# A change to a kernel

A Trainium2 kernel in raw Bass for eight cores. Each change is traced through the code before it is run; then its result is given, and at the end why.

## The inputs

The reference program's inputs, by name, type and shape, before any split over the cores:

~~~text
x: float32 [2, 2048, 512]
ctx_768: float32 [2, 77, 384]
L0_xattn_norm_g: float32 [512]
L0_xattn_norm_b: float32 [512]
L0_xattn_tnorm_g: float32 [384]
L0_xattn_tnorm_b: float32 [384]
L0_xattn_Wq: float32 [512, 512]
L0_xattn_bq: float32 [512]
L0_xattn_Wk: float32 [384, 512]
L0_xattn_bk: float32 [512]
L0_xattn_Wv: float32 [384, 512]
L0_xattn_bv: float32 [512]
L0_ffn_U1: float32 [512, 128]
L0_ffn_V1: float32 [128, 2048]
L0_ffn_b1: float32 [2048]
L0_ffn_U2: float32 [2048, 128]
L0_ffn_V2: float32 [128, 512]
L0_ffn_b2: float32 [512]
~~~

## The kernel

This version passes the check below.

~~~python
from contextlib import ExitStack
import numpy as np
import concourse.bass as bass
from concourse import mybir
ALU = mybir.AluOpType
ACT = mybir.ActivationFunctionType
AX = mybir.AxisListType
F32 = mybir.dt.float32
F32R = mybir.dt.float32r
P = 128
CORES = 8
EPS = 1e-5
HEADS = 16
DMA = 16
VECS = (("ng", 4), ("nb", 4), ("tg", 3), ("tb", 3), ("bq", 4), ("bk", 4), ("b1", 16))
def xattn_ffn(nc, x, ctx, vecs, rows, Wq, Wk, Wv, U1, V1, U2, V2, out):
    TB, D = x.shape
    N, L = ctx.shape
    F = V1.shape[1]
    RANK = V2.shape[0]
    HD = D // HEADS
    DC, LC, FC, TT = D // P, L // P, F // P, TB // P
    J = P // HD
    G = HEADS // J
    VW = HD + 1
    HH = HEADS // 2
    DH = D // 2
    TH = TB // 2
    PAIRS = HEADS // 2
    SCALE = float(HD) ** -0.5
    RING = 3
    assert TB == 512 and D == 512 and RANK == P and J == 4 and DC == G
    with ExitStack() as stack:
        def sb(name, shape, dt=F32):
            return stack.enter_context(nc.sbuf_tensor(name, shape, dt))
        def sem(name):
            return stack.enter_context(nc.semaphore(name))
        xs = sb("xs", [P, TT, D])
        xn = sb("xn", [P, TT, D])
        x1 = sb("x1", [P, TT, D])
        xt = sb("xt", [P, DC, TB])
        x1t = sb("x1t", [P, DC, TB])
        wq = sb("wq", [P, G, DC * P])
        wk = sb("wk", [P, LC, D])
        wv = sb("wv", [P, LC, D])
        u1 = sb("u1", [P, DC, RANK])
        u1_chunks = sb("u1_chunks", [P, RANK])
        v1 = sb("v1", [P, F])
        u2 = sb("u2", [P, FC, RANK])
        v2 = sb("v2", [P, D])
        q = sb("q", [P, G, TB])
        kf = sb("kf", [P, G, N])
        kbd = sb("kbd", [P, G, J * N])
        c_raw = sb("c_raw", [N, L])
        c_nrm = sb("c_nrm", [N, L])
        c_t = sb("c_t", [P, LC, N])
        vs = sb("vs", [N, HEADS, VW])
        w = sb("w", [N, 2, HEADS, TH])
        yt = sb("yt", [P, TT, DH])
        dg = sb("dg", [P, TT, P])
        mid = sb("mid", [P, TB])
        mid2 = sb("mid2", [P, TB])
        h = sb("h", [P, FC, TH])
        row_v = sb("row_v", [N, D])
        row_o = sb("row_o", [P, D])
        vec = sb("vec", [P, sum(n for _, n in VECS)])
        ident = sb("ident", [P, P])
        ident_r = sb("ident_r", [P, P], F32R)
        mhalf = sb("mhalf", [P, 1])
        inv_d = sb("inv_d", [P, 1])
        bks = sb("bks", [P, G])
        table = sb("table", [P, 1])
        mneg = sb("mneg", [P, TT, HEADS], F32R)
        rinv = sb("rinv", [P, TT, 2, HH])
        cst = sb("cst", [N, 6]); cmv = sb("cmv", [N, 2]); cvar = sb("cvar", [N, 1]); crs = sb("crs", [N, 1])
        st1 = sb("st1", [P, TT, 6]); mv1 = sb("mv1", [P, TT, 2]); var1 = sb("var1", [P, TT])
        rs1 = sb("rs1", [P, TT]); nmr1 = sb("nmr1", [P, TT])
        st2 = sb("st2", [P, TT, 2, 6]); mv2 = sb("mv2", [P, TT, 2]); var2 = sb("var2", [P, TT]); rs2 = sb("rs2", [P, TT])
        x1b = xn
        xo = xs
        col, at = {}, 0
        for name, n in VECS:
            col[name] = vec[:, at:at + n]
            at += n
        bank = [stack.enter_context(nc.psum_tensor(f"bank{i}", [P, 512], F32)) for i in range(8)]
        ctx_bank, key_bank, val_bank, mean_bank = bank[5], bank[4], bank[6], bank[5]
        turn_bank = [bank[0:2], bank[4:6]]
        q_bank = [[bank[6], bank[7], bank[6], bank[7]], [bank[7], bank[6], bank[7], bank[6]]]
        max_bank = bank[2:4]
        sc_bank = bank[0:2]
        pv_bank = [[bank[4:6], bank[6:8]], [bank[2:4], bank[4:6]]]
        back_bank = [bank[6:8], bank[2:4]]
        p_bank = [bank[6], bank[4]]
        h_bank = [bank[7], bank[0], bank[1]]
        u2_bank = [bank[6], bank[5]]
        out_bank = [bank[2], bank[3], bank[4], bank[6]]
        ctx_in = sem("ctx_in"); vec_in = sem("vec_in"); rowv_in = sem("rowv_in"); rowo_in = sem("rowo_in")
        x_in = [sem(f"x_in{t}") for t in range(TT)]
        wq_in = [sem(f"wq_in{g}") for g in range(G)]
        wk_in = [sem(f"wk_in{c}") for c in range(LC)]
        wv_in = sem("wv_in"); u1_in = sem("u1_in"); v1_in = sem("v1_in"); u2_in = sem("u2_in"); v2_in = sem("v2_in")
        out_done = sem("out_done")
        consts = sem("consts"); ident_done = sem("ident_done"); identr_done = sem("identr_done"); zeroed = sem("zeroed")
        ctx_step = sem("ctx_step"); ctx_rstd = sem("ctx_rstd"); ctx_norm = sem("ctx_norm")
        ct_full = sem("ct_full"); ct_done = sem("ct_done")
        st1_step = sem("st1_step"); ln1_var = sem("ln1_var"); ln1_rstd = sem("ln1_rstd"); ln1_nmr = sem("ln1_nmr")
        norm_act = sem("norm_act"); norm_dve = sem("norm_dve")
        xt_full = sem("xt_full"); xt_act = sem("xt_act"); xt_dve = sem("xt_dve")
        k_full = sem("k_full"); bks_done = sem("bks_done"); kf_done = sem("kf_done"); kbd_done = sem("kbd_done")
        kbd_pool = sem("kbd_pool")
        v_full = sem("v_full"); v_done = sem("v_done")
        u1_sum = sem("u1_sum"); mean_full = sem("mean_full"); u1_done = sem("u1_done")
        q_full = sem("q_full"); q_done = sem("q_done")
        max_full = sem("max_full"); max_done = sem("max_done")
        sc_full = sem("sc_full"); exp_done = sem("exp_done")
        pv_full = sem("pv_full"); rinv_done = sem("rinv_done"); div_done = sem("div_done")
        x1_done = sem("x1_done"); st2_done = sem("st2_done"); ln2_step = sem("ln2_step")
        ln2_var = sem("ln2_var"); ln2_rstd = sem("ln2_rstd"); dg_done = sem("dg_done")
        back_full = sem("back_full"); x1t_act = sem("x1t_act"); x1t_dve = sem("x1t_dve")
        p_full = sem("p_full"); mid_done = sem("mid_done")
        h_full = sem("h_full"); gelu_done = sem("gelu_done"); h_used = sem("h_used");
        mid2_done = sem("mid2_done"); x1b_done = sem("x1b_done"); out_full = sem("out_full"); out_sum = sem("out_sum")
        def half_cols(half):
            return slice(TH * half, TH * (half + 1))
        block = stack.enter_context(nc.Block())
        @block.sync
        def _(sp):
            sp.dma_start(c_raw[:], ctx).then_inc(ctx_in, DMA)
            for t in range(2):
                sp.dma_start(xs[:, t, :], x[P * t:P * (t + 1), :]).then_inc(x_in[t], DMA)
            sp.dma_start(vec[:], vecs).then_inc(vec_in, DMA)
            for c in range(LC):
                sp.dma_start(wk[:, c, :], Wk[:, c, :]).then_inc(wk_in[c], DMA)
            for g in range(G):
                sp.dma_start(wq[:, g, :], Wq[g]).then_inc(wq_in[g], DMA)
            for t in range(2, TT):
                sp.dma_start(xs[:, t, :], x[P * t:P * (t + 1), :]).then_inc(x_in[t], DMA)
            sp.dma_start(wv[:], Wv).then_inc(wv_in, DMA)
            sp.dma_start(row_v[:], rows[:, 0:D].to_broadcast([N, D])).then_inc(rowv_in, DMA)
            sp.dma_start(u1[:], U1).then_inc(u1_in, DMA)
            sp.dma_start(v1[:], V1).then_inc(v1_in, DMA)
            sp.dma_start(u2[:], U2).then_inc(u2_in, DMA)
            sp.dma_start(v2[:], V2).then_inc(v2_in, DMA)
            sp.dma_start(row_o[:], rows[:, D:2 * D].to_broadcast([P, D])).then_inc(rowo_in, DMA)
            for t in range(TT):
                sp.wait_ge(out_sum, t + 1)
                sp.dma_start(out[P * t:P * (t + 1), :], xo[:, t, :]).then_inc(out_done, DMA)
            sp.wait_ge(out_done, DMA * TT)
        @block.tensor
        def _(pe):
            def warm_up(n):
                for _ in range(n):
                    pe.matmul(key_bank[:, 0:P], ident[:], ident[:], start=True, stop=True)
            def turn(t):
                half, i = divmod(t, 2)
                if t % 2:
                    pe.wait_ge(norm_dve, half + 1)
                else:
                    pe.wait_ge(norm_act, half + 1)
                if t == 2:
                    pe.wait_ge(ct_done, LC)
                    pe.wait_ge(kf_done, 1)
                for c in range(DC):
                    o = turn_bank[half][c // 2]
                    at = TH * (c % 2) + P * i
                    mm = pe.transpose(o[:, at:at + P], xn[:, t, P * c:P * (c + 1)], ident[:])
                    if i == 1 and c % 2 == 1:
                        mm.then_inc(xt_full, 1)
            def keys():
                for c in range(LC):
                    pe.wait_ge(wk_in[c], DMA)
                    pe.wait_ge(ct_done, c + 1)
                    for g in range(G):
                        mm = pe.matmul(key_bank[:, N * g:N * (g + 1)], wk[:, c, P * g:P * (g + 1)], c_t[:, c, :],
                                       start=(c == 0 and g == 0), stop=(c == LC - 1 and g == G - 1))
                mm.then_inc(k_full, 1)
            def values():
                pe.wait_ge(wv_in, DMA)
                pe.wait_ge(q_done, G)
                for c in range(LC):
                    mm = pe.matmul(val_bank[0:N, :], c_t[:, c, :], wv[:, c, :], start=(c == 0), stop=(c == LC - 1))
                mm.then_inc(v_full, 1)
            def mean_u1():
                pe.wait_ge(u1_sum, 1)
                pe.wait_ge(xt_dve, 4)
                pe.matmul(mean_bank[:, 0:RANK], inv_d[:].to_broadcast([P, P]), u1_chunks[:], start=True,
                          stop=True).then_inc(mean_full, 1)
            def project_q(half, g):
                o = q_bank[half][g]
                n = G * half + g
                if half == 0:
                    pe.wait_ge(wq_in[g], DMA)
                if half == 1 and g == 1:
                    pe.wait_ge(v_done, 1)
                if n >= 2:
                    pe.wait_ge(q_done, n - 1)
                for i, c in enumerate((0, 2, 1, 3)):
                    if g == 0:
                        pe.wait_ge(xt_dve if c >= 2 else xt_act, 2 * half + i // 2 + 1)
                    mm = pe.matmul(o[:, 0:TH], wq[:, g, P * c:P * (c + 1)], xt[:, c, half_cols(half)],
                                   start=(i == 0), stop=(i == DC - 1))
                mm.then_inc(q_full, 1)
            def max_pass(half, g):
                for i in range(2):
                    s, t = 2 * (G * half + g) + i, 2 * half + i
                    if i == 0:
                        pe.wait_ge(q_done, G * half + g + 1)
                    if s == 0:
                        pe.wait_ge(kbd_done, 2)
                        pe.wait_ge(kbd_pool, 2)
                    if s >= 2:
                        pe.wait_ge(max_done, s - 1)
                    pe.matmul(max_bank[s % 2][:, 0:J * N], q[:, g, P * t:P * (t + 1)], kbd[:, g, :],
                              start=True, stop=True).then_inc(max_full, 1)
            def scores(half, pair):
                n = PAIRS * half + pair
                o = sc_bank[n % 2]
                if n >= 2:
                    pe.wait_ge(exp_done, n - 1)
                g = 2 * pair // J
                pe.wait_ge(max_done, 2 * (G * half + g) + 2)
                if n == 0:
                    pe.wait_ge(identr_done, 1)
                for i in range(2):
                    j = 2 * (pair % 2) + i
                    hd = 2 * pair + i
                    pe.matmul(o[0:N, TH * i:TH * (i + 1)], kbd[:, g, N * j:N * (j + 1)], q[:, g, half_cols(half)],
                              start=True, stop=False)
                    for k in range(2):
                        at = TH * i + P * k
                        mm = pe.matmul(o[0:N, at:at + P], mneg[:, 2 * half + k, hd:hd + 1].to_broadcast([P, N]),
                                       ident_r[:], start=False, stop=(k == 1))
                mm.then_inc(sc_full, 1)
            def weights_values(half, heads):
                for hd in heads:
                    hh, i = divmod(hd, HH)
                    if hd % 2 == 0:
                        pe.wait_ge(exp_done, PAIRS * half + hd // 2 + 1)
                    if half == 0 and hd == 0:
                        pe.wait_ge(v_done, 1)
                        pe.wait_ge(u1_done, 1)
                    if half == 0 and hd == HH:
                        pe.wait_ge(q_done, 2 * G)
                    if half == 1 and hd == 0:
                        pe.wait_ge(max_done, 4 * G)
                    if half == 1 and hd == HH:
                        pe.wait_ge(div_done, 2)
                    for k in range(2):
                        mm = pe.matmul(pv_bank[half][hh][k][:, VW * i:VW * (i + 1)],
                                       w[:, half, hd, P * k:P * (k + 1)], vs[:, hd, :], start=True, stop=True)
                        if i == HH - 1:
                            mm.then_inc(pv_full, 1)
            def turn_back(half):
                pe.wait_ge(div_done, 4 if half == 0 else 8)
                for b in range(2):
                    for k in range(2):
                        t = 2 * half + k
                        pe.wait_ge(dg_done, t + 1)
                        for c in (2 * b, 2 * b + 1):
                            at = TH * (c % 2) + P * k
                            mm = pe.matmul(back_bank[half][b][:, at:at + P], x1[:, t, P * c:P * (c + 1)], dg[:, t, :],
                                           start=True, stop=True)
                    mm.then_inc(back_full, 1)
            def down1(half):
                for i, c in enumerate((0, 1, 2, 3)):
                    if c % 2 == 0:
                        pe.wait_ge(x1t_dve if c >= 2 else x1t_act, half + 1)
                    mm = pe.matmul(p_bank[half][:, 0:TH], u1[:, c, :], x1t[:, c, half_cols(half)],
                                   start=(i == 0), stop=(i == DC - 1))
                mm.then_inc(p_full, 1)
            def hidden(half, f):
                n = FC * half + f
                if f == 0:
                    pe.wait_ge(mid_done, half + 1)
                if n == 0:
                    pe.wait_ge(v1_in, DMA)
                    pe.wait_ge(x1t_dve, 1)
                if n == 1:
                    pe.wait_ge(exp_done, 2 * PAIRS)
                if n >= RING:
                    pe.wait_ge(gelu_done, n + 1 - RING)
                pe.matmul(h_bank[n % RING][:, 0:TH], v1[:, P * f:P * (f + 1)], mid[:, half_cols(half)],
                          start=True, stop=True).then_inc(h_full, 1)
            def down2(half, f):
                n = FC * half + f
                pe.wait_ge(gelu_done, n + 1)
                if n == 0:
                    pe.wait_ge(u2_in, DMA)
                pe.matmul(u2_bank[half][:, 0:TH], u2[:, f, :], h[:, f, :], start=(f == 0),
                          stop=(f == FC - 1)).then_inc(h_used, 1)
            def up2(half):
                pe.wait_ge(mid2_done, half + 1)
                if half == 0:
                    pe.wait_ge(v2_in, DMA)
                    pe.wait_ge(x1t_act, 2)
                    pe.wait_ge(x1t_dve, 2)
                for t in (2 * half, 2 * half + 1):
                    pe.matmul(out_bank[t][:], mid2[:, P * t:P * (t + 1)], v2[:], start=True,
                              stop=True).then_inc(out_full, 1)
            pe.wait_ge(ident_done, 1)
            warm_up(9)
            pe.wait_ge(ctx_norm, 1)
            for c in range(LC):
                mm = pe.transpose(ctx_bank[:, N * c:N * (c + 1)], c_nrm[:, P * c:P * (c + 1)], ident[0:N, 0:N])
            mm.then_inc(ct_full, 1)
            warm_up(6)
            turn(0)
            turn(1)
            keys()
            project_q(0, 0)
            project_q(0, 1)
            max_pass(0, 0)
            project_q(0, 2)
            max_pass(0, 1)
            scores(0, 0)
            project_q(0, 3)
            scores(0, 1)
            max_pass(0, 2)
            scores(0, 2)
            scores(0, 3)
            turn(2)
            max_pass(0, 3)
            scores(0, 4)
            turn(3)
            scores(0, 5)
            values()
            scores(0, 6)
            project_q(1, 0)
            scores(0, 7)
            project_q(1, 1)
            max_pass(1, 0)
            project_q(1, 2)
            max_pass(1, 1)
            project_q(1, 3)
            mean_u1()
            max_pass(1, 2)
            scores(1, 0)
            weights_values(0, range(0, 4))
            max_pass(1, 3)
            scores(1, 1)
            weights_values(0, range(4, 8))
            scores(1, 2)
            weights_values(0, range(8, 12))
            scores(1, 3)
            weights_values(0, range(12, 16))
            for pair in range(4, PAIRS):
                scores(1, pair)
                weights_values(1, range(2 * pair - 8, 2 * pair - 6))
            turn_back(0)
            weights_values(1, range(8, 12))
            down1(0)
            weights_values(1, range(12, 16))
            for f in range(RING):
                hidden(0, f)
            for f in range(FC):
                down2(0, f)
                if f == 7:
                    turn_back(1)
                if f == 10:
                    down1(1)
                if f + RING < FC:
                    hidden(0, f + RING)
                else:
                    hidden(1, f + RING - FC)
            for f in range(FC):
                down2(1, f)
                if f == 3:
                    up2(0)
                if f + RING < FC:
                    hidden(1, f + RING)
            up2(1)
        @block.scalar
        def _(act):
            def normalise(t):
                act.wait_ge(ln1_nmr, t // 2 + 1)
                act.activation(xn[:, t, :], xs[:, t, :], ACT.Identity, bias=nmr1[:, t:t + 1],
                               scale=rs1[:, t:t + 1]).then_inc(norm_act, 1)
            def turned(half):
                act.wait_ge(xt_full, 2 * half + 1)
                for c in range(2):
                    act.activation(xt[:, c, half_cols(half)], turn_bank[half][0][:, TH * c:TH * (c + 1)], ACT.Identity,
                                   bias=col["nb"][:, c:c + 1], scale=col["ng"][:, c:c + 1]).then_inc(xt_act, 1)
            def query(half, g):
                act.wait_ge(q_full, G * half + g + 1)
                act.activation(q[:, g, half_cols(half)], q_bank[half][g][:, 0:TH], ACT.Identity,
                               bias=col["bq"][:, g:g + 1]).then_inc(q_done, 1)
            def exponent(half, pair):
                n = PAIRS * half + pair
                act.wait_ge(sc_full, n + 1)
                act.activation(w[:, half, 2 * pair:2 * pair + 2, :].rearrange("n a t -> n (a t)"),
                               sc_bank[n % 2][0:N, :], ACT.Exp).then_inc(exp_done, 1)
            def gelu(half, f):
                n = FC * half + f
                act.wait_ge(h_full, n + 1)
                if half:
                    act.wait_ge(h_used, f + 1)
                act.activation(h[:, f, :], h_bank[n % RING][:, 0:TH], ACT.Gelu_apprx_tanh,
                               bias=col["b1"][:, f:f + 1]).then_inc(gelu_done, 1)
            def turned_back(half):
                act.wait_ge(back_full, 2 * half + 1)
                act.activation(x1t[:, 0:2, half_cols(half)],
                               back_bank[half][0][:].rearrange("p (c t) -> p c t", c=2), ACT.Copy).then_inc(x1t_act, 1)
            act.wait_ge(consts, 1)
            act.activation(table[:], mhalf[:], ACT.Exp)
            act.wait_ge(vec_in, DMA)
            act.wait_ge(ct_full, 1)
            for c in range(LC):
                act.activation(c_t[:, c, :], ctx_bank[:, N * c:N * (c + 1)], ACT.Identity, bias=col["tb"][:, c:c + 1],
                               scale=col["tg"][:, c:c + 1]).then_inc(ct_done, 1)
            normalise(0)
            turned(0)
            query(0, 0)
            query(0, 1)
            query(0, 2)
            exponent(0, 0)
            query(0, 3)
            normalise(2)
            for pair in range(1, 5):
                exponent(0, pair)
            turned(1)
            exponent(0, 5)
            exponent(0, 6)
            query(1, 0)
            exponent(0, 7)
            for g in range(1, G):
                query(1, g)
            for pair in range(PAIRS):
                exponent(1, pair)
            act.activation(table[:], mhalf[:], ACT.Gelu_apprx_tanh)
            turned_back(0)
            for f in range(FC):
                if f == 8:
                    turned_back(1)
                gelu(0, f)
            for f in range(FC):
                gelu(1, f)
        @block.vector
        def _(dve):
            def stats1(t):
                dve.wait_ge(x_in[t], DMA)
                dve.bn_stats(st1[:, t, :], xs[:, t, :]).then_inc(st1_step, 1)
                dve.wait_ge(st1_step, 2 * t + 1)
                dve.bn_aggr(mv1[:, t, :], st1[:, t, :]).then_inc(st1_step, 1)
                dve.wait_ge(st1_step, 2 * t + 2)
                dve.tensor_scalar(var1[:, t:t + 1], mv1[:, t, 1:2], 1.0 + EPS, EPS * EPS, ALU.mult,
                                  ALU.add).then_inc(ln1_var, 1)
            def shift1(t):
                dve.wait_ge(ln1_rstd, t + 1)
                dve.scalar_tensor_tensor(out=nmr1[:, t:t + 1], in0=mv1[:, t, 0:1], scalar=-1.0, in1=rs1[:, t:t + 1],
                                         op0=ALU.mult, op1=ALU.mult).then_inc(ln1_nmr, 1)
            def normalise(t):
                dve.wait_ge(ln1_rstd, t + 1)
                dve.tensor_scalar(xn[:, t, :], xs[:, t, :], mv1[:, t, 0:1], rs1[:, t:t + 1], ALU.subtract,
                                  ALU.mult).then_inc(norm_dve, 1)
            def turned(half):
                dve.wait_ge(xt_full, 2 * half + 2)
                for c in range(2, DC):
                    dve.tensor_scalar(xt[:, c, half_cols(half)], turn_bank[half][1][:, TH * (c - 2):TH * (c - 1)],
                                      col["ng"][:, c:c + 1], col["nb"][:, c:c + 1], ALU.mult, ALU.add).then_inc(xt_dve, 1)
            def reduce_max(half, g):
                for i in range(2):
                    s, t = 2 * (G * half + g) + i, 2 * half + i
                    dve.wait_ge(max_full, s + 1)
                    dve.tensor_reduce(mneg[:, t, J * g:J * (g + 1)],
                                      max_bank[s % 2][:, 0:J * N].rearrange("p (j n) -> p j n", j=J), AX.X, ALU.max,
                                      negate=True).then_inc(max_done, 1)
            def attended(half, hh):
                n = 2 * (2 * half + hh)
                cols = slice(DH * hh, DH * (hh + 1))
                for k in range(2):
                    b = pv_bank[half][hh][k][:, 0:HH * VW].rearrange("p (h w) -> p h w", w=VW)
                    dve.wait_ge(pv_full, n + k + 1)
                    dve.reciprocal(rinv[:, 2 * half + k, hh, :], b[:, :, HD]).then_inc(rinv_done, 1)
                for k in range(2):
                    t = 2 * half + k
                    b = pv_bank[half][hh][k][:, 0:HH * VW].rearrange("p (h w) -> p h w", w=VW)
                    dve.wait_ge(rinv_done, n + k + 1)
                    if hh:
                        dve.wait_ge(x1_done, n - 2 + k + 1)
                    dve.tensor_tensor(yt[:, t, :].rearrange("p (h d) -> p h d", d=HD), b[:, :, 0:HD],
                                      rinv[:, t, hh, :].unsqueeze(2).to_broadcast([P, HH, HD]), ALU.mult).then_inc(div_done, 1)
                for k in range(2):
                    t = 2 * half + k
                    dve.wait_ge(div_done, n + k + 1)
                    dve.tensor_tensor(x1[:, t, cols], xs[:, t, cols], yt[:, t, :], ALU.add).then_inc(x1_done, 1)
                for k in range(2):
                    t = 2 * half + k
                    dve.wait_ge(x1_done, n + k + 1)
                    dve.bn_stats(st2[:, t, hh, :], x1[:, t, cols]).then_inc(st2_done, 1)
            def variance2(half):
                two = slice(2 * half, 2 * half + 2)
                dve.wait_ge(st2_done, 4 * half + 4)
                for t in (2 * half, 2 * half + 1):
                    ins = dve.bn_aggr(mv2[:, t, :], st2[:, t, :, :])
                ins.then_inc(ln2_step, 1)
                dve.wait_ge(ln2_step, half + 1)
                dve.tensor_scalar(var2[:, two], mv2[:, two, 1], EPS, None, ALU.add).then_inc(ln2_var, 1)
            def diagonal(half):
                dve.wait_ge(ln2_rstd, half + 1)
                for t in (2 * half, 2 * half + 1):
                    dve.tensor_scalar(dg[:, t, :], ident[:], rs2[:, t:t + 1], None, ALU.mult).then_inc(dg_done, 1)
            def turned_back(half):
                dve.wait_ge(back_full, 2 * half + 2)
                dve.tensor_copy(x1t[:, 2:4, half_cols(half)],
                                back_bank[half][1][:].rearrange("p (c t) -> p c t", c=2)).then_inc(x1t_dve, 1)
            def middle(half):
                dve.wait_ge(p_full, half + 1)
                dve.tensor_copy(mid[:, half_cols(half)], p_bank[half][:, 0:TH]).then_inc(mid_done, 1)
            def middle2(half):
                dve.wait_ge(h_used, FC * (half + 1))
                dve.tensor_copy(mid2[:, half_cols(half)], u2_bank[half][:, 0:TH]).then_inc(mid2_done, 1)
            def result(t):
                dve.wait_ge(x1b_done, t + 1)
                dve.wait_ge(out_full, t + 1)
                dve.tensor_tensor(xo[:, t, :], out_bank[t][:], x1b[:, t, :], ALU.add).then_inc(out_sum, 1)
            dve.wait_ge(ctx_in, DMA)
            dve.bn_stats(cst[:], c_raw[:]).then_inc(ctx_step, 1)
            dve.wait_ge(ctx_step, 1)
            dve.bn_aggr(cmv[:], cst[:]).then_inc(ctx_step, 1)
            dve.wait_ge(ctx_step, 2)
            dve.tensor_scalar(cvar[:], cmv[:, 1:2], EPS, None, ALU.add).then_inc(ctx_step, 1)
            stats1(0)
            dve.wait_ge(ctx_rstd, 1)
            dve.tensor_scalar(c_nrm[:], c_raw[:], cmv[:, 0:1], crs[:], ALU.subtract, ALU.mult).then_inc(ctx_norm, 1)
            shift1(0)
            stats1(1)
            normalise(1)
            dve.wait_ge(vec_in, DMA)
            dve.tensor_scalar(bks[:], col["bk"], SCALE, None, ALU.mult).then_inc(bks_done, 1)
            turned(0)
            dve.wait_ge(k_full, 1)
            dve.wait_ge(bks_done, 1)
            dve.scalar_tensor_tensor(out=kf[:], in0=key_bank[:, 0:G * N].rearrange("p (g n) -> p g n", g=G), scalar=SCALE,
                                     in1=bks[:].unsqueeze(2).to_broadcast([P, G, N]), op0=ALU.mult,
                                     op1=ALU.add).then_inc(kf_done, 1)
            dve.wait_ge(kf_done, 1)
            dve.wait_ge(zeroed, 1)
            for j in range(2):
                dve.tensor_copy(kbd[HD * j:HD * (j + 1), :, N * j:N * (j + 1)],
                                kf[HD * j:HD * (j + 1), :, :]).then_inc(kbd_done, 1)
            reduce_max(0, 0)
            reduce_max(0, 1)
            stats1(2)
            shift1(2)
            reduce_max(0, 2)
            stats1(3)
            normalise(3)
            reduce_max(0, 3)
            turned(1)
            dve.wait_ge(v_full, 1)
            dve.wait_ge(rowv_in, DMA)
            dve.wait_ge(zeroed, 2)
            dve.tensor_tensor(vs[:, :, 0:HD], val_bank[0:N, :].rearrange("n (h d) -> n h d", d=HD),
                              row_v[:].rearrange("n (h d) -> n h d", d=HD), ALU.add).then_inc(v_done, 1)
            dve.wait_ge(u1_in, DMA)
            dve.tensor_reduce(u1_chunks[:], u1[:].rearrange("p c n -> p n c"), AX.X, ALU.add).then_inc(u1_sum, 1)
            reduce_max(1, 0)
            reduce_max(1, 1)
            dve.wait_ge(mean_full, 1)
            dve.tensor_tensor(u1[:], u1[:], mean_bank[:, 0:RANK].unsqueeze(1).to_broadcast([P, DC, RANK]),
                              ALU.subtract).then_inc(u1_done, 1)
            reduce_max(1, 2)
            reduce_max(1, 3)
            attended(0, 0)
            attended(0, 1)
            variance2(0)
            diagonal(0)
            turned_back(0)
            attended(1, 0)
            middle(0)
            attended(1, 1)
            variance2(1)
            diagonal(1)
            turned_back(1)
            middle(1)
            middle2(0)
            result(0)
            result(1)
            middle2(1)
            result(2)
            result(3)
        @block.gpsimd
        def _(pool):
            pool.memset(mhalf[:], -0.5).then_inc(consts, 1)
            pool.memset(ident[:], 0.0).then_inc(consts, 1)
            pool.memset(inv_d[:], 1.0 / D)
            pool.wait_ge(consts, 2)
            pool.affine_select(out=ident[:], in_=ident[:], compare_op=ALU.not_equal, fill=1.0, base=0,
                               pattern=[[-1, P]], channel_multiplier=1).then_inc(ident_done, 1)
            pool.memset(kbd[:], 0.0).then_inc(zeroed, 1)
            pool.memset(vs[:, :, HD:VW], 1.0).then_inc(zeroed, 1)
            pool.wait_ge(ident_done, 1)
            pool.tensor_copy(ident_r[:], ident[:]).then_inc(identr_done, 1)
            pool.wait_ge(ctx_step, 3)
            pool.tensor_tensor(crs[:], cvar[:], mhalf[0:N, :], ALU.pow).then_inc(ctx_rstd, 1)
            for t in range(2):
                pool.wait_ge(ln1_var, t + 1)
                pool.tensor_tensor(rs1[:, t:t + 1], var1[:, t:t + 1], mhalf[:], ALU.pow).then_inc(ln1_rstd, 1)
            pool.wait_ge(kf_done, 1)
            for j in range(2, J):
                pool.tensor_copy(kbd[HD * j:HD * (j + 1), :, N * j:N * (j + 1)],
                                 kf[HD * j:HD * (j + 1), :, :]).then_inc(kbd_pool, 1)
            for t in range(2, TT):
                pool.wait_ge(ln1_var, t + 1)
                pool.tensor_tensor(rs1[:, t:t + 1], var1[:, t:t + 1], mhalf[:], ALU.pow).then_inc(ln1_rstd, 1)
            pool.wait_ge(rowo_in, DMA)
            for half in range(2):
                two = slice(2 * half, 2 * half + 2)
                pool.wait_ge(ln2_var, half + 1)
                pool.tensor_tensor(rs2[:, two], var2[:, two], mhalf[:].to_broadcast([P, 2]), ALU.pow).then_inc(ln2_rstd, 1)
                for t in (2 * half, 2 * half + 1):
                    pool.wait_ge(x1_done, 4 * half + 4)
                    pool.tensor_tensor(x1b[:, t, :], x1[:, t, :], row_o[:], ALU.add).then_inc(x1b_done, 1)
def build():
    nc = bass.Bass("TRN2", target_bir_lowering=False, num_devices=CORES)
    shapes = [("x", (512, 512)), ("ctx", (77, 384)), ("vecs", (P, sum(n for _, n in VECS))), ("rows", (1, 1024)),
              ("Wq", (4, P, 512)), ("Wk", (P, 3, 512)), ("Wv", (P, 3, 512)), ("U1", (P, 4, 128)), ("V1", (P, 2048)),
              ("U2", (P, 16, 128)), ("V2", (P, 512))]
    args = [nc.dram_tensor(f"in_{n}", s, F32, kind="ExternalInput").ap() for n, s in shapes]
    args.append(nc.dram_tensor("out", (512, 512), F32, kind="ExternalOutput").ap())
    xattn_ffn(nc, *args)
    return nc
def kernel(**inputs):
    from concourse.bass_utils import run_bass_kernel_spmd
    a = {n: np.asarray(v) for n, v in inputs.items()}
    att, ffn = "L0_xattn_", "L0_ffn_"
    x, ctx = a["x"], a["ctx_768"]
    B, T, D = x.shape
    per_batch = CORES // B
    TB = T // per_batch
    def chunked(w):
        return w.reshape(-1, P, w.shape[1]).transpose(1, 0, 2)
    vec_of = {"ng": att + "norm_g", "nb": att + "norm_b", "tg": att + "tnorm_g", "tb": att + "tnorm_b",
              "bq": att + "bq", "bk": att + "bk", "b1": ffn + "b1"}
    wq = chunked(a[att + "Wq"]).reshape(P, -1, D // P, P).transpose(2, 0, 1, 3).reshape(D // P, P, D)
    shared = {
        "vecs": np.concatenate([a[vec_of[n]].reshape(-1, P).T for n, _ in VECS], axis=1),
        "rows": np.concatenate([a[att + "bv"], a[ffn + "b2"]]).reshape(1, -1),
        "Wq": wq, "Wk": chunked(a[att + "Wk"]), "Wv": chunked(a[att + "Wv"]), "U1": chunked(a[ffn + "U1"]),
        "V1": a[ffn + "V1"], "U2": chunked(a[ffn + "U2"]), "V2": a[ffn + "V2"],
    }
    shared = {f"in_{n}": np.ascontiguousarray(v) for n, v in shared.items()}
    maps = []
    for c in range(CORES):
        b, i = divmod(c, per_batch)
        maps.append({"in_x": np.ascontiguousarray(x[b, TB * i:TB * (i + 1)]), "in_ctx": np.ascontiguousarray(ctx[b]), **shared})
    r = run_bass_kernel_spmd(build(), maps, core_ids=list(range(CORES)))
    return np.stack([r.results[c]["out"] for c in range(CORES)]).reshape(B, T, D)
~~~

## The check

Each version is built for the chip and then run in the instruction-level simulator with its race detector on. The run must end, and the outputs must be finite and agree with the reference within bounds. A version can fail by a data race, a semaphore race, a deadlock, NaN or inf, wrong values, a read of memory that it has not written, or a refusal by the build. The simulator fills memory that was never written with NaN and refuses most reads of bytes that still belong to an earlier tile.

## Change 1, to the kernel above

~~~diff
--- before.py
+++ after.py
@@ -50,7 +50,6 @@
         v2 = sb("v2", [P, D])
         q = sb("q", [P, G, TB])
         kf = sb("kf", [P, G, N])
-        kbd = sb("kbd", [P, G, J * N])
         c_raw = sb("c_raw", [N, L])
         c_nrm = sb("c_nrm", [N, L])
         c_t = sb("c_t", [P, LC, N])
@@ -65,12 +64,14 @@
         row_o = sb("row_o", [P, D])
         vec = sb("vec", [P, sum(n for _, n in VECS)])
         ident = sb("ident", [P, P])
-        ident_r = sb("ident_r", [P, P], F32R)
+        select_raw = sb("select_raw", [P, G])
         mhalf = sb("mhalf", [P, 1])
         inv_d = sb("inv_d", [P, 1])
         bks = sb("bks", [P, G])
         table = sb("table", [P, 1])
-        mneg = sb("mneg", [P, TT, HEADS], F32R)
+        mneg = sb("mneg", [P, TT, P])
+        mneg_t = sb("mneg_t", [P, TB], F32R)
+        select = sb("select", [P, G, N], F32R)
         rinv = sb("rinv", [P, TT, 2, HH])
         cst = sb("cst", [N, 6]); cmv = sb("cmv", [N, 2]); cvar = sb("cvar", [N, 1]); crs = sb("crs", [N, 1])
         st1 = sb("st1", [P, TT, 6]); mv1 = sb("mv1", [P, TT, 2]); var1 = sb("var1", [P, TT])
@@ -82,36 +83,36 @@
         for name, n in VECS:
             col[name] = vec[:, at:at + n]
             at += n
-        bank = [stack.enter_context(nc.psum_tensor(f"bank{i}", [P, 512], F32)) for i in range(8)]
+        quad = stack.enter_context(nc.psum_tensor("quad", [P, J, 512], F32))
+        high = [stack.enter_context(nc.psum_tensor(f"bank{i}", [P, 512], F32))[:] for i in range(J, 8)]
+        bank = [quad[:, i, :] for i in range(J)] + high
         ctx_bank, key_bank, val_bank, mean_bank = bank[5], bank[4], bank[6], bank[5]
         turn_bank = [bank[0:2], bank[4:6]]
         q_bank = [[bank[6], bank[7], bank[6], bank[7]], [bank[7], bank[6], bank[7], bank[6]]]
-        max_bank = bank[2:4]
-        sc_bank = bank[0:2]
-        pv_bank = [[bank[4:6], bank[6:8]], [bank[2:4], bank[4:6]]]
-        back_bank = [bank[6:8], bank[2:4]]
-        p_bank = [bank[6], bank[4]]
-        h_bank = [bank[7], bank[0], bank[1]]
-        u2_bank = [bank[6], bank[5]]
-        out_bank = [bank[2], bank[3], bank[4], bank[6]]
+        turned_max = bank[0]
+        pv_bank = [[bank[4:6], bank[6:8]], [bank[4:6], bank[6:8]]]
+        back_bank = [bank[0:2], bank[4:6]]
+        p_bank = [bank[2], bank[6]]
+        h_bank = [bank[3], bank[0], bank[1]]
+        u2_bank = [bank[2], bank[7]]
+        out_bank = [bank[4], bank[5], bank[6], bank[2]]
         ctx_in = sem("ctx_in"); vec_in = sem("vec_in"); rowv_in = sem("rowv_in"); rowo_in = sem("rowo_in")
         x_in = [sem(f"x_in{t}") for t in range(TT)]
         wq_in = [sem(f"wq_in{g}") for g in range(G)]
         wk_in = [sem(f"wk_in{c}") for c in range(LC)]
         wv_in = sem("wv_in"); u1_in = sem("u1_in"); v1_in = sem("v1_in"); u2_in = sem("u2_in"); v2_in = sem("v2_in")
         out_done = sem("out_done")
-        consts = sem("consts"); ident_done = sem("ident_done"); identr_done = sem("identr_done"); zeroed = sem("zeroed")
+        consts = sem("consts"); ident_done = sem("ident_done"); select_sum = sem("select_sum"); select_done = sem("select_done"); zeroed = sem("zeroed")
         ctx_step = sem("ctx_step"); ctx_rstd = sem("ctx_rstd"); ctx_norm = sem("ctx_norm")
         ct_full = sem("ct_full"); ct_done = sem("ct_done")
         st1_step = sem("st1_step"); ln1_var = sem("ln1_var"); ln1_rstd = sem("ln1_rstd"); ln1_nmr = sem("ln1_nmr")
         norm_act = sem("norm_act"); norm_dve = sem("norm_dve")
         xt_full = sem("xt_full"); xt_act = sem("xt_act"); xt_dve = sem("xt_dve")
-        k_full = sem("k_full"); bks_done = sem("bks_done"); kf_done = sem("kf_done"); kbd_done = sem("kbd_done")
-        kbd_pool = sem("kbd_pool")
+        k_full = sem("k_full"); bks_done = sem("bks_done"); kf_done = sem("kf_done")
         v_full = sem("v_full"); v_done = sem("v_done")
         u1_sum = sem("u1_sum"); mean_full = sem("mean_full"); u1_done = sem("u1_done")
         q_full = sem("q_full"); q_done = sem("q_done")
-        max_full = sem("max_full"); max_done = sem("max_done")
+        max_full = sem("max_full"); max_done = sem("max_done"); mt_full = sem("mt_full"); mt_done = sem("mt_done")
         sc_full = sem("sc_full"); exp_done = sem("exp_done")
         pv_full = sem("pv_full"); rinv_done = sem("rinv_done"); div_done = sem("div_done")
         x1_done = sem("x1_done"); st2_done = sem("st2_done"); ln2_step = sem("ln2_step")
@@ -201,50 +202,54 @@
                                    start=(i == 0), stop=(i == DC - 1))
                 mm.then_inc(q_full, 1)
             def max_pass(half, g):
-                for i in range(2):
-                    s, t = 2 * (G * half + g) + i, 2 * half + i
-                    if i == 0:
-                        pe.wait_ge(q_done, G * half + g + 1)
-                    if s == 0:
-                        pe.wait_ge(kbd_done, 2)
-                        pe.wait_ge(kbd_pool, 2)
-                    if s >= 2:
-                        pe.wait_ge(max_done, s - 1)
-                    pe.matmul(max_bank[s % 2][:, 0:J * N], q[:, g, P * t:P * (t + 1)], kbd[:, g, :],
-                              start=True, stop=True).then_inc(max_full, 1)
-            def scores(half, pair):
-                n = PAIRS * half + pair
-                o = sc_bank[n % 2]
-                if n >= 2:
-                    pe.wait_ge(exp_done, n - 1)
-                g = 2 * pair // J
-                pe.wait_ge(max_done, 2 * (G * half + g) + 2)
+                n = G * half + g
+                pe.wait_ge(q_done, n + 1)
                 if n == 0:
-                    pe.wait_ge(identr_done, 1)
-                for i in range(2):
-                    j = 2 * (pair % 2) + i
-                    hd = 2 * pair + i
-                    pe.matmul(o[0:N, TH * i:TH * (i + 1)], kbd[:, g, N * j:N * (j + 1)], q[:, g, half_cols(half)],
-                              start=True, stop=False)
-                    for k in range(2):
-                        at = TH * i + P * k
-                        mm = pe.matmul(o[0:N, at:at + P], mneg[:, 2 * half + k, hd:hd + 1].to_broadcast([P, N]),
-                                       ident_r[:], start=False, stop=(k == 1))
+                    pe.wait_ge(kf_done, 1)
+                if g:
+                    pe.wait_ge(max_done, n)
+                elif half:
+                    pe.wait_ge(exp_done, G)
+                for k in range(2):
+                    t = 2 * half + k
+                    for j in range(J):
+                        rows_j = slice(HD * j, HD * (j + 1))
+                        mm = pe.matmul(quad[:, j, N * k:N * (k + 1)], q[rows_j, g, P * t:P * (t + 1)], kf[rows_j, g, :],
+                                       start=True, stop=True)
+                mm.then_inc(max_full, 1)
+            def turn_max(half):
+                pe.wait_ge(max_done, G * (half + 1))
+                for k in range(2):
+                    mm = pe.transpose(turned_max[:, P * k:P * (k + 1)], mneg[:, 2 * half + k, :], ident[:])
+                mm.then_inc(mt_full, 1)
+            def scores(half, g):
+                n = G * half + g
+                if g:
+                    pe.wait_ge(exp_done, n)
+                else:
+                    pe.wait_ge(mt_done, half + 1)
+                if n == 0:
+                    pe.wait_ge(select_done, 1)
+                for j in range(J):
+                    rows_j = slice(HD * j, HD * (j + 1))
+                    pe.matmul(quad[0:N, j, 0:TH], kf[rows_j, g, :], q[rows_j, g, half_cols(half)], start=True, stop=False)
+                for j in range(J):
+                    rows_j = slice(HD * j, HD * (j + 1))
+                    mm = pe.matmul(quad[0:N, j, 0:TH], select[rows_j, g, :], mneg_t[rows_j, half_cols(half)],
+                                   start=False, stop=True)
                 mm.then_inc(sc_full, 1)
             def weights_values(half, heads):
                 for hd in heads:
                     hh, i = divmod(hd, HH)
-                    if hd % 2 == 0:
-                        pe.wait_ge(exp_done, PAIRS * half + hd // 2 + 1)
+                    if hd % J == 0:
+                        pe.wait_ge(exp_done, G * half + hd // J + 1)
                     if half == 0 and hd == 0:
                         pe.wait_ge(v_done, 1)
                         pe.wait_ge(u1_done, 1)
                     if half == 0 and hd == HH:
                         pe.wait_ge(q_done, 2 * G)
-                    if half == 1 and hd == 0:
-                        pe.wait_ge(max_done, 4 * G)
-                    if half == 1 and hd == HH:
-                        pe.wait_ge(div_done, 2)
+                    if half == 1 and hd % HH == 0:
+                        pe.wait_ge(div_done, 2 * hd // HH + 2)
                     for k in range(2):
                         mm = pe.matmul(pv_bank[half][hh][k][:, VW * i:VW * (i + 1)],
                                        w[:, half, hd, P * k:P * (k + 1)], vs[:, hd, :], start=True, stop=True)
@@ -252,6 +257,8 @@
                             mm.then_inc(pv_full, 1)
             def turn_back(half):
                 pe.wait_ge(div_done, 4 if half == 0 else 8)
+                if half == 0:
+                    pe.wait_ge(exp_done, 2 * G)
                 for b in range(2):
                     for k in range(2):
                         t = 2 * half + k
@@ -275,8 +282,6 @@
                 if n == 0:
                     pe.wait_ge(v1_in, DMA)
                     pe.wait_ge(x1t_dve, 1)
-                if n == 1:
-                    pe.wait_ge(exp_done, 2 * PAIRS)
                 if n >= RING:
                     pe.wait_ge(gelu_done, n + 1 - RING)
                 pe.matmul(h_bank[n % RING][:, 0:TH], v1[:, P * f:P * (f + 1)], mid[:, half_cols(half)],
@@ -312,44 +317,41 @@
             max_pass(0, 0)
             project_q(0, 2)
             max_pass(0, 1)
-            scores(0, 0)
             project_q(0, 3)
-            scores(0, 1)
             max_pass(0, 2)
-            scores(0, 2)
-            scores(0, 3)
             turn(2)
             max_pass(0, 3)
-            scores(0, 4)
             turn(3)
-            scores(0, 5)
+            turn_max(0)
             values()
-            scores(0, 6)
+            scores(0, 0)
             project_q(1, 0)
-            scores(0, 7)
+            scores(0, 1)
             project_q(1, 1)
-            max_pass(1, 0)
+            scores(0, 2)
             project_q(1, 2)
-            max_pass(1, 1)
+            scores(0, 3)
             project_q(1, 3)
             mean_u1()
+            weights_values(0, range(0, 4))
+            max_pass(1, 0)
+            weights_values(0, range(4, 8))
+            max_pass(1, 1)
+            weights_values(0, range(8, 12))
             max_pass(1, 2)
+            weights_values(0, range(12, 16))
+            max_pass(1, 3)
+            turn_max(1)
             scores(1, 0)
-            weights_values(0, range(0, 4))
-            max_pass(1, 3)
             scores(1, 1)
-            weights_values(0, range(4, 8))
+            weights_values(1, range(0, 4))
             scores(1, 2)
-            weights_values(0, range(8, 12))
+            weights_values(1, range(4, 8))
             scores(1, 3)
-            weights_values(0, range(12, 16))
-            for pair in range(4, PAIRS):
-                scores(1, pair)
-                weights_values(1, range(2 * pair - 8, 2 * pair - 6))
+            weights_values(1, range(8, 12))
             turn_back(0)
-            weights_values(1, range(8, 12))
+            weights_values(1, range(12, 16))
             down1(0)
-            weights_values(1, range(12, 16))
             for f in range(RING):
                 hidden(0, f)
             for f in range(FC):
@@ -384,11 +386,10 @@
                 act.wait_ge(q_full, G * half + g + 1)
                 act.activation(q[:, g, half_cols(half)], q_bank[half][g][:, 0:TH], ACT.Identity,
                                bias=col["bq"][:, g:g + 1]).then_inc(q_done, 1)
-            def exponent(half, pair):
-                n = PAIRS * half + pair
+            def exponent(half, g):
+                n = G * half + g
                 act.wait_ge(sc_full, n + 1)
-                act.activation(w[:, half, 2 * pair:2 * pair + 2, :].rearrange("n a t -> n (a t)"),
-                               sc_bank[n % 2][0:N, :], ACT.Exp).then_inc(exp_done, 1)
+                act.activation(w[:, half, J * g:J * (g + 1), :], quad[0:N, :, 0:TH], ACT.Exp).then_inc(exp_done, 1)
             def gelu(half, f):
                 n = FC * half + f
                 act.wait_ge(h_full, n + 1)
@@ -412,20 +413,19 @@
             query(0, 0)
             query(0, 1)
             query(0, 2)
+            normalise(2)
+            query(0, 3)
+            turned(1)
             exponent(0, 0)
-            query(0, 3)
-            normalise(2)
-            for pair in range(1, 5):
-                exponent(0, pair)
-            turned(1)
-            exponent(0, 5)
-            exponent(0, 6)
             query(1, 0)
-            exponent(0, 7)
-            for g in range(1, G):
-                query(1, g)
-            for pair in range(PAIRS):
-                exponent(1, pair)
+            exponent(0, 1)
+            query(1, 1)
+            exponent(0, 2)
+            query(1, 2)
+            exponent(0, 3)
+            query(1, 3)
+            for g in range(G):
+                exponent(1, g)
             act.activation(table[:], mhalf[:], ACT.Gelu_apprx_tanh)
             turned_back(0)
             for f in range(FC):
@@ -458,12 +458,17 @@
                     dve.tensor_scalar(xt[:, c, half_cols(half)], turn_bank[half][1][:, TH * (c - 2):TH * (c - 1)],
                                       col["ng"][:, c:c + 1], col["nb"][:, c:c + 1], ALU.mult, ALU.add).then_inc(xt_dve, 1)
             def reduce_max(half, g):
-                for i in range(2):
-                    s, t = 2 * (G * half + g) + i, 2 * half + i
-                    dve.wait_ge(max_full, s + 1)
-                    dve.tensor_reduce(mneg[:, t, J * g:J * (g + 1)],
-                                      max_bank[s % 2][:, 0:J * N].rearrange("p (j n) -> p j n", j=J), AX.X, ALU.max,
-                                      negate=True).then_inc(max_done, 1)
+                n = G * half + g
+                if n == 0:
+                    dve.wait_ge(zeroed, 2)
+                dve.wait_ge(max_full, n + 1)
+                for k in range(2):
+                    ins = dve.tensor_reduce(mneg[:, 2 * half + k, g:g + HD * (J - 1) + 1:HD],
+                                            quad[:, :, N * k:N * (k + 1)], AX.X, ALU.max, negate=True)
+                ins.then_inc(max_done, 1)
+            def turned_max_copy(half):
+                dve.wait_ge(mt_full, half + 1)
+                dve.tensor_copy(mneg_t[:, half_cols(half)], turned_max[:, 0:TH]).then_inc(mt_done, 1)
             def attended(half, hh):
                 n = 2 * (2 * half + hh)
                 cols = slice(DH * hh, DH * (hh + 1))
@@ -513,6 +518,9 @@
                 dve.wait_ge(x1b_done, t + 1)
                 dve.wait_ge(out_full, t + 1)
                 dve.tensor_tensor(xo[:, t, :], out_bank[t][:], x1b[:, t, :], ALU.add).then_inc(out_sum, 1)
+            dve.wait_ge(ident_done, 1)
+            dve.tensor_reduce(select_raw[:], ident[:].rearrange("p (j i) -> p i j", j=J)[:, 0:G, :], AX.X,
+                              ALU.add).then_inc(select_sum, 1)
             dve.wait_ge(ctx_in, DMA)
             dve.bn_stats(cst[:], c_raw[:]).then_inc(ctx_step, 1)
             dve.wait_ge(ctx_step, 1)
@@ -533,11 +541,6 @@
             dve.scalar_tensor_tensor(out=kf[:], in0=key_bank[:, 0:G * N].rearrange("p (g n) -> p g n", g=G), scalar=SCALE,
                                      in1=bks[:].unsqueeze(2).to_broadcast([P, G, N]), op0=ALU.mult,
                                      op1=ALU.add).then_inc(kf_done, 1)
-            dve.wait_ge(kf_done, 1)
-            dve.wait_ge(zeroed, 1)
-            for j in range(2):
-                dve.tensor_copy(kbd[HD * j:HD * (j + 1), :, N * j:N * (j + 1)],
-                                kf[HD * j:HD * (j + 1), :, :]).then_inc(kbd_done, 1)
             reduce_max(0, 0)
             reduce_max(0, 1)
             stats1(2)
@@ -546,21 +549,22 @@
             stats1(3)
             normalise(3)
             reduce_max(0, 3)
+            turned_max_copy(0)
             turned(1)
             dve.wait_ge(v_full, 1)
             dve.wait_ge(rowv_in, DMA)
-            dve.wait_ge(zeroed, 2)
             dve.tensor_tensor(vs[:, :, 0:HD], val_bank[0:N, :].rearrange("n (h d) -> n h d", d=HD),
                               row_v[:].rearrange("n (h d) -> n h d", d=HD), ALU.add).then_inc(v_done, 1)
             dve.wait_ge(u1_in, DMA)
             dve.tensor_reduce(u1_chunks[:], u1[:].rearrange("p c n -> p n c"), AX.X, ALU.add).then_inc(u1_sum, 1)
-            reduce_max(1, 0)
-            reduce_max(1, 1)
             dve.wait_ge(mean_full, 1)
             dve.tensor_tensor(u1[:], u1[:], mean_bank[:, 0:RANK].unsqueeze(1).to_broadcast([P, DC, RANK]),
                               ALU.subtract).then_inc(u1_done, 1)
+            reduce_max(1, 0)
+            reduce_max(1, 1)
             reduce_max(1, 2)
             reduce_max(1, 3)
+            turned_max_copy(1)
             attended(0, 0)
             attended(0, 1)
             variance2(0)
@@ -587,19 +591,15 @@
             pool.wait_ge(consts, 2)
             pool.affine_select(out=ident[:], in_=ident[:], compare_op=ALU.not_equal, fill=1.0, base=0,
                                pattern=[[-1, P]], channel_multiplier=1).then_inc(ident_done, 1)
-            pool.memset(kbd[:], 0.0).then_inc(zeroed, 1)
+            pool.memset(mneg[:], 0.0).then_inc(zeroed, 1)
             pool.memset(vs[:, :, HD:VW], 1.0).then_inc(zeroed, 1)
-            pool.wait_ge(ident_done, 1)
-            pool.tensor_copy(ident_r[:], ident[:]).then_inc(identr_done, 1)
             pool.wait_ge(ctx_step, 3)
             pool.tensor_tensor(crs[:], cvar[:], mhalf[0:N, :], ALU.pow).then_inc(ctx_rstd, 1)
             for t in range(2):
                 pool.wait_ge(ln1_var, t + 1)
                 pool.tensor_tensor(rs1[:, t:t + 1], var1[:, t:t + 1], mhalf[:], ALU.pow).then_inc(ln1_rstd, 1)
-            pool.wait_ge(kf_done, 1)
-            for j in range(2, J):
-                pool.tensor_copy(kbd[HD * j:HD * (j + 1), :, N * j:N * (j + 1)],
-                                 kf[HD * j:HD * (j + 1), :, :]).then_inc(kbd_pool, 1)
+            pool.wait_ge(select_sum, 1)
+            pool.tensor_copy(select[:], select_raw[:].unsqueeze(2).to_broadcast([P, G, N])).then_inc(select_done, 1)
             for t in range(2, TT):
                 pool.wait_ge(ln1_var, t + 1)
                 pool.tensor_tensor(rs1[:, t:t + 1], var1[:, t:t + 1], mhalf[:], ALU.pow).then_inc(ln1_rstd, 1)
~~~

### Trace

1. Hunks in order.
 - SBUF: `kbd` and `ident_r` go. `select_raw`, `select` (F32R) and `mneg_t` (F32R) arrive, and `mneg` becomes F32 [P, 4, 128].
 - PSUM: banks 0-3 become one tensor `quad`; the max, score, pv, back, p, h, u2 and out banks are reassigned.
 - Semaphores: `select_sum`, `select_done`, `mt_full` and `mt_done` arrive; `kbd_done`, `kbd_pool` and `identr_done` go.
 - PE: `max_pass` and `scores` use 32-row slices, `turn_max` is new, the waits in `weights_values`, `turn_back` and `hidden` change, and the issue order changes.
 - ACT: `exponent` covers four heads, with a new order.
 - DVE: `reduce_max` is strided, `turned_max_copy` and the `select_raw` reduction are new, the kbd copies go, and half 1's reductions move after u1.
 - Pool: `mneg` is zeroed, `select` is filled, and the kbd and ident_r copies go.

2. Selector. In `ident[:].rearrange("p (j i) -> p i j", j=J)[:, 0:G, :]`, i has size 32 and j size 4. The reduction gives `select_raw[p, i] = 1` when p % 32 == i, for i in 0..3. DVE waits `ident_done` 1 before it, and Pool waits `select_sum` before it broadcasts to [P, 4, 77]. PE waits `select_done` at n == 0. All of `select` is written.

3. Head mapping. `mneg[:, t, g:g + 97:32]` names columns g, g+32, g+64 and g+96; for g=3 the last is 99, inside 128. After the transpose, row 32j+g holds minus the max of head 4g+j. `select[rows_j, g, :]` is one only at row 32j+g, so each of the 77 outputs gets that value. Could the other rows bring NaN through 0*NaN? Columns with p % 32 >= 4 are written only by the Pool memset. `reduce_max(0, 0)` waits `zeroed` 2 before it writes, and `turn_max` waits `max_done` 4 or 8, which covers both memset and reductions. Columns of all four g are finite. Rounding the shift to F32R is common to all 77 keys of a token and head, so the division by the ones column of `vs` cancels it.

4. Operand legality. K is 32 rows starting at 0, 32, 64 or 96, all tile positions in the Trainium skill's TensorE page. In `max_pass` row tile j writes bank j: k=0 uses columns 0:77 and k=1 uses 77:154, both with start. The second start clears bits only, and nothing accumulates there. The PSUM page forbids different row tiles in one bank at once; here each bank has one row tile during the pass. In `scores`, tile j starts columns 0:256 of bank j, and the select matmul from the same tile adds to the same 77 partitions and columns. Four open groups lie in four banks, so no start clears another's bits. F32R operands are both F32R and are written by DVE and Pool copies. The transpose has F32 input, identity and output.

5. Multi-bank reads: `quad[:, :, N*k:N*(k+1)]` is [P,4,77] reduced to [P,4]. `quad[0:N, :, 0:TH]` is [77,4,256] against `w[:, half, 4g:4g+4, :]` of equal shape. The skill's advanced page allows one instruction to read several PSUM banks. 1024 elements is below ScalarE's 4K.

6. Half 0 quad reuse. `turned(0)` reads banks 0 and 1; `project_q(0,0)` waited `xt_act` 2 and `xt_dve` 2 before `max_pass(0,0)`. `max_pass(0,1)` waits `max_done` 1, and (0,3) waits 3. `turn_max(0)` writes bank 0 after `max_done` 4. `scores(0,0)` waits `mt_done` 1, after DVE's copy. `scores(0,1)` waits `exp_done` 1. `max_pass(1,0)` waits `exp_done` 4, `(1,1)` waits `max_done` 5, `turn_max(1)` waits 8, `scores(1,0)` waits `mt_done` 2, `scores(1,3)` waits `exp_done` 7. Each previous reader is covered.

7. Banks 4-7. Bank 4 was read by ACT `turned(1)` (`xt_act` 4, waited in `project_q(1,0)`); bank 5 by the u1 subtraction (`u1_done`, waited at hd 0). Banks 6 and 7 need `q_done` 8 at hd 8. For half 1, `2 * hd // HH + 2` is 2 at hd 0 and 4 at hd 8, matching DVE's divisions of (0,0) and (0,1). `project_q(1,0)` waits only `q_done` 3 for bank 7, but `values()` waited 4 earlier.

8. Tail banks. `turn_back(0)` uses banks 0 and 1 after `exp_done` 8. `down1(0)` uses bank 2, also behind that wait. Does dropping `exp_done` in `hidden` n=1 leave bank 0 open? `turn_back(0)` has waited it, and `down1(0)` waited `x1t_act` 1 and `x1t_dve` 1, closing banks 0 and 1. Bank 2 as `u2_bank[0]` follows `mid_done` 1. Bank 3 follows `exp_done` 8. `turn_back(1)` waits `div_done` 8, so 4, 5, 6 and 7 are free for back, p and u2. `out_bank` 4 and 5 follow `x1t_act` 2 and `x1t_dve` 2; bank 6 follows `mid_done` 2 in `hidden(1,0)`; bank 2 follows `mid2_done` 1. All closed.

9. Deadlock, first half. PE `turn(2)` needs ACT `normalise(2)`, which needs `shift1(2)`, after `reduce_max(0,1)`, whose `max_pass` is issued earlier. Pool's rs1 for t=2 stands behind `select_sum`, DVE's first work. `max_pass(0,3)` needs ACT `query(0,3)`, behind `normalise(2)` with `project_q(0,3)` already issued. `turn(3)` needs `normalise(3)`, behind `reduce_max(0,2)`, issued. ACT alternates exponent(0,g) and query(1,g); PE alternates scores(0,g) and project_q(1,g) in the same order. `values` feeds `v_done` before `project_q(1,1)`.

10. Deadlock, second half. `weights_values(0, 0..3)` needs `u1_done`, now placed before `reduce_max(1,0)`, so DVE reaches it without `max_pass(1,0)`. `weights_values(1,0..3)` needs `div_done` 2; DVE reaches `attended(0,0)` after `turned_max_copy(1)`, whose transpose is issued, and pv_full 1-2 are issued. At hd 8, `div_done` 4 rests on half 0's heads 8..15, issued. `turn_back(0)` needs `dg_done` 2, through variance2, Pool and `diagonal(0)`, none waiting on later PE work. DVE `attended(1,1)` needs `pv_full` 8, issued before `down1(0)`. No cycle.

11. Removed waits. The DVE wait `zeroed` 2 before `vs` moved into `reduce_max(0,0)`, earlier on DVE. `kf_done` is waited by PE at n == 0; DVE and Pool no longer read `kf`. `ident_done` for Pool guarded only the removed copy. Single increments after two reductions, or on the last of several matmuls, rely on in-order completion: ScalarE/VectorE queues are strict FIFO and TensorE matmuls complete in program order, per the PSUM page. SBUF shrinks: removed 4928+512+256 bytes, added 2048+2048+1232+16.

12. Weighing: no suspicion survived. The riskiest new access is `turn_max` writing bank 0 between the max reads and the scores, closed by `pe.wait_ge(max_done, G * (half + 1))` before and `mt_done` after. Residual risk is in builder treatment of 32-row F32R tiles. The forecast is a pass.

Verdict before the run: it passes the check (chance of passing: 88 in 100).

### Result

The version passed the check. It also gave the right result on a Trainium2 chip.

## Why change 1 passed

A near version failed with a data race:

~~~text
PsumBankConflict: PSUM bank conflict (core 0): Activation READ(quad) and the earlier PE WRITE(quad) both use PSUM bank 0, partitions 0-31, and nothing orders them: the earlier instruction is PE instruction #272 and engine Activation is only synchronized with PE instructions through #262.
Prior Instruction I-426 :  PE Matmult out=[dt.float32@quad_set+256:[[2048, 128], [1, 128]]] in=[dt.float32@dg_set:[[512, 128], [1, 128]], dt.float32@x1_set+128:[[2048, 128], [1, 128]]] start_tensor_calc=True stop_tensor_calc=True tile_size=(128, 128) tile_position=(0, 0) 
[cut]
~~~

From that version to this one:

~~~diff
--- before.py
+++ after.py
@@ -258,4 +258,6 @@
             def turn_back(half):
                 pe.wait_ge(div_done, 4 if half == 0 else 8)
+                if half == 0:
+                    pe.wait_ge(exp_done, 2 * G)
                 for b in range(2):
                     for k in range(2):
~~~

The easiest place to break is the return transpose of half 0. `back_bank` for half 0 is now `bank[0:2]`, part of `quad`, which `exponent(1, g)` reads through `quad[0:N, :, 0:TH]`. PE issues `scores(1, 3)`, then `weights_values(1, range(8, 12))`, then `turn_back(0)`. The weights wait only for `exp_done` 4 + 2 + 1 = 7, and `div_done` 4 concerns DVE's division of half 0. Neither says that `exponent(1, 3)`, the eighth exponent, has read its banks. `pe.wait_ge(exp_done, 2 * G)` says so.

The near version lacks exactly that wait. The message names an Activation read of `quad` against PE instruction #272, a write at offset 256 from `x1_set+128` and `dg_set`: `turn_back(0)` with b=0, k=0, c=1. Activation is synchronized through #262. After the last matmul of `scores(1, 3)` come eight weights matmuls and two return matmuls, the second of which is #272, so #262 is likely that last matmul of `scores(1, 3)`. The message calls the PE write the earlier access, so the exponent may not yet have read the scores when they are overwritten.

The rule comes from the message, which reports an unordered access to one bank and partitions 0-31. The PSUM page agrees: two engines on one bank and quadrant must be ordered. In the starting kernel half 0 turned back into `bank[6:8]`, away from the score banks. The simulator pass and the separate chip result are both reported.

The trace in hindsight. The forecast was right. Step 8 decided it: "`turn_back(0)` uses banks 0 and 1 after `exp_done` 8", and the same wait also covers bank 2 and bank 3 for the later phases. Its account is brief: it does not say that the preceding weights stop at `exp_done` 7, and step 12 names `turn_max` as the riskiest access instead. The result settles the doubt left in step 12: the builder and the chip accept the 32-row F32R tiles.

To carry over. When a PSUM bank gets a new use that now overlaps an activation's multi-bank read, compare the last semaphore count the writer has waited for with the count of the last reader, here 7 against 8.
